# A change to a kernel

A Trainium2 kernel in raw Bass. Each change is traced through the code before it is run; then its result is given, and at the end why.

## The inputs

From the reference program:

~~~python
kernel_name = 'mk_seq_preln_d1_jaxref_r4_0ed402'
~~~

The reference program's inputs, by name, type and shape:

~~~text
L0_attn_x: float32 [4, 1024, 256]
L0_attn_Wq: float32 [256, 256]
L0_attn_bq: float32 [256]
L0_attn_Wk: float32 [256, 256]
L0_attn_bk: float32 [256]
L0_attn_Wv: float32 [256, 256]
L0_attn_bv: float32 [256]
L0_attn_Wo: float32 [256, 256]
L0_attn_bo: float32 [256]
L0_ffn_norm_weight: float32 [256]
L0_ffn_gate_weight: bfloat16 [8, 256]
L0_ffn_gate_bias: bfloat16 [8]
L0_ffn_mlp1_weight: bfloat16 [8, 512, 256]
L0_ffn_mlp1_bias: bfloat16 [8, 512]
L0_ffn_mlp2_weight: bfloat16 [8, 256, 256]
L0_ffn_mlp2_bias: bfloat16 [8, 256]
~~~

## The kernel

This version passes the check below. Parts that the changes do not touch are left out, as marked.

~~~python
from contextlib import ExitStack
import concourse.bass as bass
from concourse import mybir
FP32 = mybir.dt.float32
FP32R = mybir.dt.float32r
BF16 = mybir.dt.bfloat16
INT32 = mybir.dt.int32
ALU = mybir.AluOpType
ACT = mybir.ActivationFunctionType
AX_X = mybir.AxisListType.X
P = 128
B, L, E = 4, 1024, 256
H, HD = 16, 16
NE, TOPK, FI = 8, 2, 256
LIMIT, ALPHA, EPS = 7.0, 1.702, 1e-5
CT = E // P
TT = L // P
HG = 4
NG = H // HG
KT = L // P
STEPS = NG * KT
C = 512
NCH = L // C
TC = C // P
NF = 2 * NE
SROWS = 6 * HD
MROWS = 2
VW = HD + 1
SCALE = HD ** -0.5
SAFE_SCORE = 60.0
PRODUCTS = ((0, 3), (1, 2), (2, 1))
def looped(value):
    return not isinstance(value, int)
def block_kernel(nc, x, wqk, bqk, wv, bv, wo, bo, nw, gate, gate_b, w1, b1, w2, b2, rope, ident_in, heads_in, rank_in, ones_in,
                 out, safe_score=SAFE_SCORE):
    AT = {"x_next": 8, "stats1": 1, "rstd1": 1, "xn": 4, "xT0": 7, "xT1": 8, "qk0": 10, "qk1": 12, "qk2": 22,
          "qk3": 30, "rope": 2, "part1": 3, "length": 5, "part2": 7, "part3": 10, "v0": 37, "v1": 42, "gmax": 1,
          "guard": 4, "flag": 6, "x1_in": 0, "x1_b": 11, "wo0": 13, "wo1": 14, "stats2": 15, "rstd2": 16, "xc": 17, "ss":
          18, "ms": 18, "rrms": 20, "nf": 22, "nfT": 24, "logits": 26, "gates1": 26, "etop": 27, "gates2": 28,
# ... lines 40 to 42 left out
    PREP = {}
    POST = {}
    EXPERTS = {}
    def place(table, half, *stages):
        table.setdefault(divmod(half, 2), []).extend(stages)
    for st in ("x_next", "stats1", "rstd1", "xn"):
# ... lines 49 to 55 left out
        for st in ("rope", "part1", "length", "part2", "part3"):
            place(PREP, h + AT[st], (st, a))
    for st in ("gmax", "guard", "flag"):
        place(PREP, h + AT["length"] + AT[st], (st, 0))
    for st in ("x1_in", "x1_b", "stats2", "rstd2", "xc", "ss", "ms", "rrms", "nf", "nfT", "logits", "gates1", "etop",
               "gates2", "combT"):
# ... lines 62 to 72 left out
        h, after = (FFN0 + (i * 3 // 2 * 2 if PAIRED else 3 * i) for i in (f, f + 1))
        for st, off in (("tanh", TANH), ("hidden", HIDDEN), ("w2", W2AT), ("lo", LO)):
            place(EXPERTS, (after + off - 2) if off >= 2 else h + off, (st, f))
    h = FFN0 + ((NF + LAG - 1) * 3 // 2 * 2 if PAIRED else 3 * (NF + LAG - 1)) + 1
    FINAL = h // 2
    place(EXPERTS, h, ("final", 0))
    ORDER = ("down", "tanh", "hidden", "w2", "lo", "up", "final")
    for l in EXPERTS.values():
        l.sort(key=lambda e: (ORDER.index(e[0]), e[1]))
    HEAD = [("stats1", 0, 0), ("rstd1", 0, 0), ("xn", 0, 0), ("x_in", 0, 1), ("early", 0, 0), ("xT", 0, 0), ("xT", 1, 0)]
    for i in range(4 * NCH + 2):
        tile = [(j % 4, j // 4) for j in (i, i - 1, i - 2)]
        if i < 4 * NCH:
# ... lines 86 to 90 left out
        if i == 0:
            HEAD += [("stats1", 0, 1), ("rstd1", 0, 1)]
        if i == 1:
            HEAD += [("xn", 0, 1), ("x_next", 0, 1)]
        if i == 2:
            HEAD += [("weights", 0, 0)]
        if i % 4 == 3:
            HEAD += [("v", 0, i // 4), ("v", 1, i // 4)]
        if i == 3:
            HEAD += [("xT", 0, 1), ("xT", 1, 1)]
        if 1 <= i <= 4 * NCH:
            HEAD += [("part1", *tile[1])]
        if i < 4 * NCH:
            HEAD += [("sum", *tile[0])]
    HEAD += [("gmax", 0, 1), ("guard", 0, 1), ("flag", 0, 1)]
    HEAD_BANKS = 4
    FILLS = ("xT", "qk", "v", "length", "guard", "wo", "nfT", "logits", "combT", "b2")
    PREP_FILLS = sum(st in FILLS and st != "guard" for l in PREP.values() for st, _ in l)
    POST_FILLS = sum(st in FILLS for l in POST.values() for st, _ in l)
    class Beside:
        def at(self, base, b, n, prep, post):
            self.n, self.last = base, None
            if looped(base) or base:
                for step in range(STEPS):
                    for half in range(2):
                        for _ in self.stages(b, n, step, half, prep, post, False):
                            pass
                self.n = base
# ... lines 119 to 135 left out
        def head(self):
            made = []
            for st, a, n in HEAD:
                k = (self.n, made[-HEAD_BANKS] if len(made) >= HEAD_BANKS else None, True)
                if st in FILLS:
                    made.append((st, a, n))
                    self.n, self.last = self.n + 1, made[-1]
                yield st, a, 0, n, k
    ctx = ExitStack()
    with ctx:
        def sb(name, shape, dt):
            return ctx.enter_context(nc.sbuf_tensor(name, shape, dt))
        def ps(name, shape, dt):
            return ctx.enter_context(nc.psum_tensor(name, shape, dt))
        def sem(name):
            return ctx.enter_context(nc.semaphore(name))
        def scratch(name, shape, dt):
            return nc.dram_tensor(name, shape, dt, kind="Internal").ap()
        q_scr = scratch("q_scr", (B, NCH, 3, E, C), BF16)
        k_scr = scratch("k_scr", (B, 3, E, L), BF16)
        m_scr = scratch("m_scr", (B, MROWS, H, L), BF16)
        o_scr = scratch("o_scr", (B * NCH, NG, P, C), FP32)
        rec_scr = scratch("rec_scr", (B * NCH, NG, HG, C), FP32)
        wqk_sb = sb("wqk_sb", [P, CT, 2 * E], FP32)
        bqk_sb = sb("bqk_sb", [P, 4], FP32)
        wv_sb = sb("wv_sb", [P, CT, E], FP32)
        bv_sb = sb("bv_sb", [P, E], FP32)
        wo_sb = sb("wo_sb", [P, CT, E], FP32)
        bo_sb = sb("bo_sb", [P, E], FP32)
# ... lines 165 to 177 left out
        rank = sb("rank", [P, NE], FP32)
        half_pow = sb("half_pow", [P, TC], FP32)
        X = sb("X", [P, TC, E], FP32)
        xn = sb("xn", [P, TC, E], FP32)
        xnT = sb("xnT", [P, CT, C], FP32)
        qb = sb("qb", [P, 2, C], FP32)
        sw = sb("sw", [P, 2, C], FP32)
        rot = sb("rot", [P, 2, C], FP32)
# ... lines 186 to 188 left out
        V = sb("V", [P, KT, H, VW], FP32)
        Qs = sb("Qs", [P, 2, HG, C], BF16)
        Ks = sb("Ks", [P, 2, HG, L], BF16)
        probs = sb("probs", [P, 2, HG * C], FP32)
        O = sb("O", [P, 2, C], FP32)
        Op = sb("Op", [P, CT, C], FP32)
        rec_b = sb("rec_b", [P, C], FP32)
        sums_c = sb("sums_c", [P, 16], FP32)
        rec_c = sb("rec_c", [P, 16], FP32)
        Mt = sb("Mt", [H, MROWS, L], BF16)
        mx = sb("mx", [P, TT, H], FP32)
        X1s = sb("X1s", [P, 2, TC, E], FP32)
        xc = sb("xc", [P, 2, TC, E], BF16)
        nf = sb("nf", [P, TC, E], BF16)
        x2b = sb("x2b", [P, TC, E], BF16)
        nfT = sb("nfT", [P, CT, C], BF16)
        acc = sb("acc", [P, TC, E], FP32)
        combT = sb("combT", [2 * NE, C], FP32R)
# ... lines 207 to 214 left out
        act_sb = sb("act_sb", [P, 2, C], FP32)
        st1, st2 = sb("st1", [P, TC, 6], FP32), sb("st2", [P, TC, 6], FP32)
        mv1, mv2 = sb("mv1", [P, TC, 2], FP32), sb("mv2", [P, TC, 2], FP32)
        var1, rstd1, var2, rstd2, ss, ms, rrms, top1, top2, pickm, dtop, etop, w_1, w_2 = (
            sb(n, [P, TC], FP32) for n in ("var1", "rstd1", "var2", "rstd2", "ss", "ms", "rrms", "top1", "top2",
                                           "pickm", "dtop", "etop", "w_1", "w_2"))
# ... lines 221 to 230 left out
        S = ps("S", [P, 2, 2 * C], FP32)
        OP = ps("OP", [P, C], FP32)
        A = ps("A", [P, C], FP32)
        BB = ps("BB", [P, C], FP32)
        D = ps("D", [P, C], FP32)
        c_ld, c_late, c_set, c_set2, passed = (sem(n) for n in ("c_ld", "c_late", "c_set", "c_set2", "passed"))
        d_full = sem("d_full")
        x_ld, stat1, aggr1, var1_s, rstd1_s, xn_s, xnT_s = (
            sem(n) for n in ("x_ld", "stat1", "aggr1", "var1_s", "rstd1_s", "xn_s", "xnT_s"))
# ... lines 240 to 245 left out
        ex_mm, ex_red, ex_t, m_set, m_w, m_zero = (sem(n) for n in ("ex_mm", "ex_red", "ex_t", "m_set", "m_w", "m_zero"))
# ... lines 247 to 258 left out
        cb_s, fo_s, x2_s, out_w = sem("cb_s"), sem("fo_s"), sem("x2_s"), sem("out_w")
        N_LOADS, N_LATE = 6, 12
        N_CONST_SET2 = 5
        STACK = 16 * (2 * len(PRODUCTS) + 1)
        EX_STACK = 16 * 2 * len(PRODUCTS)
        GATES1, GATING = 13, 18
        PAIRS = 2 * STEPS
        x_v = x.rearrange("b (n t p) c -> (b n) p t c", p=P, t=TC)
        out_v = out.rearrange("b (n t p) c -> (b n) p t c", p=P, t=TC)
        def bank_of(filling):
            k, _, ahead = filling
            return (D, A, BB, OP)[k % HEAD_BANKS] if ahead else D
        def in_head(u):
            return not looped(u) and u < NCH
        def alone(u):
            return not looped(u) and u == B * NCH - 1
        def expert_banks(u, i):
            if alone(u):
                s_banks = [S[:, k // 2, C * (k % 2):C * (k % 2 + 1)] for k in range(4)]
                return (A[:, :], s_banks[0])[i % 2], (BB[:, :], s_banks[1])[i % 2], s_banks[2 + i % 2]
            return A[:, :], BB[:, :], D[:, :]
        def wait_apart(engine, *waits):
            for signal, value in waits:
                engine.wait_ge(signal, value)
                engine.sem_inc(passed, 1)
        FILLED0 = NCH * PREP_FILLS + 1
        FILLED1 = FILLED0 + NCH * PREP_FILLS + 1 + POST_FILLS
        LOOP_FILLS = NCH * (PREP_FILLS + POST_FILLS) + 1
# ... lines 287 to 294 left out
            def body(b, prep, base):
                beside.at(base, b - 1, NCH - 1, True, looped(b) or b >= 1)
                for n in range(NCH):
                    w = NCH * b + n
                    for s in range(STEPS):
                        def aside(place):
                            for now in beside.stages(b, n, s, place, prep, looped(b) or w >= 1, looped(b) or w >= 2):
                                stage(*now)
                        attend(b, n, s, prep, aside)
                if prep:
                    turn(b + 1)
# ... lines 306 to 318 left out
        def _(sp):
# ... lines 320 to 333 left out
            def stack(b, n, g, signal, shifts):
# ... lines 335 to 343 left out
                if shifts:
                    sp.dma_start(Qs[SROWS:SROWS + MROWS, g % 2, :, :],
                                 m_scr[b, :, HG * g:HG * (g + 1), C * n:C * (n + 1)]).then_inc(signal, 16)
            def flag_of(b):
                return sp.value_load(exact_flag[0:1, bass.ds(b, 1)], min_val=0, max_val=1)
            def stage(st, a, bb, n, filling):
                k, bank = filling[0], bank_of(filling)
                u = NCH * bb + n
                if st == "weights":
                    sp.wait_ge(c_set2, N_CONST_SET2)
                    for i in range(B):
                        sp.dma_start(m_scr[i].rearrange("r h t -> h r t"), Mt[:, :, :]).then_inc(m_zero, 16)
                elif st == "x_in" or st == "x_next" and u + 1 < B * NCH:
                    of = u if st == "x_in" else u + 1
                    if of:
                        sp.wait_ge(xn_s, TC * of)
                    sp.dma_start(X[:, :, :], x_v[bass.ds(of, 1)].rearrange("o p t c -> (o p) t c")).then_inc(x_ld, 16)
                elif st == "part3":
                    sp.wait_ge(qk_p3, 4 * u + a + 1)
                    ch = slice(P * (a % 2), P * (a % 2 + 1))
                    to = q_scr[bb, n, :, ch, :] if a < 2 else k_scr[bb, :, ch, C * n:C * (n + 1)]
                    sp.dma_start(to.rearrange("a p t -> p a t"), parts[:, a % 2, :, :]).then_inc(scr_w[a % 2], 16)
                elif st == "x1_in":
                    if looped(bb) or bb:
                        sp.wait_ge(acc_s, 2 * u)
                    sp.dma_start(X1s[:, n, :, :], x_v[bass.ds(u, 1)].rearrange("o p t c -> (o p) t c")).then_inc(x1_ld, 16)
                elif st == "final":
                    sp.wait_ge(x2_s, 2 * (u + 1))
                    sp.dma_start(out_v[bass.ds(u, 1)].rearrange("o p t c -> (o p) t c"), acc[:, :, :]).then_inc(out_w, 16)
            def output_way(b, n, g, kt, place):
                u = NCH * b + n
                G = NG * u + g
                if (kt, place) == (0, 1):
                    sp.wait_ge(o_ev, G + 1)
                    sp.dma_start(o_scr[bass.ds(u, 1), g].rearrange("o p t -> (o p) t"), O[:, g % 2, :]).then_inc(o_w, 16)
                if (kt, place) == (1, 1):
                    wait_apart(sp, (o_w, 16 * (G + 1)))
# ... lines 381 to 453 left out
        def _(pe):
            mm = nc.tensor.matmul
            def read_of(st, a, u):
                return {"xT": (xnT_s, 2 * u + a + 1), "qk": (qk_b, 4 * u + a + 1), "length": (nrm_red, 4 * u + a + 1),
                        "guard": (nsqa_s, u // NCH + 1), "v": (vn_s, 2 * u + a + 1), "wo": (x1_s, 2 * u + a + 1), "nfT": (nfT_s, u + 1),
                        "down": (m2_ev, 2 * (NF * u + a + 1)), "logits": (gating, GATING * u + 1), "combT": (combT_s, u + 1), "b2": (acc_s, 2 * u + a + 1)}[st]
            def stage(st, a, bb, n, filling):
# ... lines 461 to 464 left out
                if st == "weights":
                    pe.wait_ge(c_late, 16 * N_LATE)
                elif st == "early":
                    pe.wait_ge(c_set, 4)
                elif st == "xT":
                    pe.wait_ge(xn_s, TC * (u + 1))
                    for t in range(TC):
                        last = nc.tensor.transpose(bank[:, P * t:P * (t + 1)], xn[:, t, P * a:P * (a + 1)], ident[:, :])
                    last.then_inc(d_full, 1)
                elif st == "qk":
                    pe.wait_ge(xnT_s, 2 * (u + 1))
                    for c in range(CT):
                        last = mm(bank[:, :], wqk_sb[:, c, P * a:P * (a + 1)], xnT[:, c, :], start=c == 0, stop=c == CT - 1)
                    last.then_inc(d_full, 1)
                elif st == "length":
                    pe.wait_ge(qk_sq, 4 * u + a + 1)
                    mm(bank[:, :], same_head[:, :], sq[:, :], start=True, stop=True).then_inc(d_full, 1)
                elif st == "guard" and n == NCH - 1:
                    pe.wait_ge(nsq_s, bb + 1)
                    for t in range(2):
                        last = nc.tensor.transpose(bank[0:1, P * t:P * (t + 1)], nsq2[:, t:t + 1], ident[:, :])
                    last.then_inc(d_full, 1)
                elif st == "v":
                    for t in range(2):
                        for c in range(CT):
                            last = mm(bank[:, E * t:E * (t + 1)], xnT[:, c, P * (2 * a + t):P * (2 * a + t + 1)], wv_sb[:, c, :],
                                      start=c == 0, stop=c == CT - 1)
                    last.then_inc(d_full, 1)
                elif st == "wo":
                    pe.wait_ge(on_s, 2 * (u + 1))
                    for t in range(2):
                        tok = P * (2 * a + t)
                        for c in range(CT):
                            last = mm(bank[:, E * t:E * (t + 1)], Op[:, c, tok:tok + P], wo_sb[:, c, :],
                                      start=c == 0, stop=c == CT - 1)
                    last.then_inc(d_full, 1)
                elif st == "nfT":
                    pe.wait_ge(nf_s, TC * (u + 1))
                    for c in range(CT):
                        for t in range(TC):
                            last = nc.tensor.transpose(bank[:, :].bitcast(BF16)[:, C * c + P * t:C * c + P * (t + 1)],
                                                       nf[:, t, P * c:P * (c + 1)], identb[:, :])
                    last.then_inc(d_full, 1)
                elif st == "logits":
                    pe.wait_ge(nfT_s, u + 1)
# ... lines 510 to 570 left out
            def scores(b, n, s, j2):
                g, kt = divmod(s, KT)
                u = NCH * b + n
                if j2 == 0 and kt == 0:
                    pe.wait_ge(st_ld[g % 2], STACK * (2 * u + g // 2 + 1))
                if s or n or looped(b) or b:
                    pe.wait_ge(exp_done, PAIRS * u + 2 * s + j2 - 1)
                for i in range(2):
                    j = 2 * j2 + i
                    last = mm(S[:, j2, C * i:C * (i + 1)], Ks[0:SROWS + MROWS, g % 2, j, P * kt:P * (kt + 1)],
                              Qs[0:SROWS + MROWS, g % 2, j, :], start=True, stop=True)
                last.then_inc(s_done, 1)
            def values(b, n, s):
                g, kt = divmod(s, KT)
                u = NCH * b + n
                pe.wait_ge(exp_done, PAIRS * u + 2 * (s + 1))
                if n == 0 and g == 0:
                    pe.wait_ge(v_s, KT * b + kt + 1)
                if kt == 0 and (g or n or looped(b) or b):
                    pe.wait_ge(o_ev, NG * u + g)
                for j in range(HG):
                    last = mm(OP[32 * j:32 * j + VW, :], V[:, kt, HG * g + j, :], probs[:, s % 2, C * j:C * (j + 1)],
                              start=kt == 0, stop=kt == KT - 1)
                last.then_inc(av_done, 1)
            def attend(b, n, s, prep, aside, place=None):
                if aside is None:
                    return
                after = (b, n, s + 1) if s + 1 < STEPS else (b, n + 1, 0) if n + 1 < NCH else None
                if after:
                    scores(*after, 0)
                aside(0)
                if after:
                    scores(*after, 1)
                values(b, n, s)
                aside(1)
            def turn(b):
# ... lines 607 to 632 left out
                scores(b, 0, 0, 1)
            pe.wait_ge(c_ld, 16 * N_LOADS)
            run(pe, Beside(), stage, attend, lambda: pe.wait_ge(c_set2, N_CONST_SET2), turn)
        @block.scalar
        def _(act):
            def stage(st, a, bb, n, filling):
                k, bank = filling[0], bank_of(filling)
                u = NCH * bb + n
                if st == "xT" and a == 0:
                    act.wait_ge(d_full, k + 1)
                    nc.scalar.copy(xnT[:, 0, :], bank[:, :]).then_inc(xnT_s, 1)
                elif st == "qk":
                    act.wait_ge(d_full, k + 1)
                    if looped(u) or u or a >= 2:
                        act.wait_ge(qk_sw, 4 * u + a - 1)
                        act.wait_ge(qk_cos, 4 * u + a - 1)
                    nc.scalar.activation(qb[:, a % 2, :], bank[:, :], ACT.Identity, bias=bqk_sb[:, a:a + 1]).then_inc(qk_b, 1)
                elif st == "part1":
                    act.wait_ge(qk_rot, 4 * u + a + 1)
                    if looped(u) or u or a >= 2:
                        act.wait_ge(scr_w[a % 2], 32 * u + 16 * (a // 2))
                    nc.scalar.copy(parts[:, a % 2, 0, :], rot[:, a % 2, :]).then_inc(qk_p1, 1)
                    if looped(u) or u or a:
                        act.wait_ge(nrm_red, 4 * u + a)
                    nc.scalar.activation(sq[:, :], rot[:, a % 2, :], ACT.Square).then_inc(qk_sq, 1)
                elif st == "part2":
                    act.wait_ge(qk_r1, 4 * u + a + 1)
                    nc.scalar.copy(parts[:, a % 2, 1, :], sw[:, a % 2, :]).then_inc(qk_p2, 1)
                elif st == "ss":
                    for t in range(TC):
                        act.wait_ge(xc_s, TC * u + t + 1)
                        if t:
                            act.wait_ge(ss_s, TC * u + t)
                        nc.scalar.activation(sqs[:, :], xc[:, n, t, :], ACT.Square, accum_out=ss[:, t:t + 1]).then_inc(ss_s, 1)
                elif st == "nfT":
                    act.wait_ge(d_full, k + 1)
                    nc.scalar.copy(nfT[:, :, :].rearrange("p c t -> p (c t)"), bank[:, :].bitcast(BF16)).then_inc(nfT_s, 1)
                elif st == "etop":
                    act.wait_ge(dtop_s, u + 1)
                    nc.scalar.activation(etop[:, :], dtop[:, :], ACT.Exp).then_inc(etop_s, 1)
                elif st == "hidden" and alone(u):
                    upper_half(a, u)
                elif st == "tanh":
                    act.wait_ge(g_s, NF * u + a + 1)
                    if looped(u) or u or a >= 2:
                        act.wait_ge(act_s, NF * u + a - 1)
                    nc.scalar.activation(th_sb[:, a % 2, :], g_sb[:, a % 2, :], ACT.Tanh, scale=ALPHA / 2).then_inc(th_s, 1)
                    e, it = divmod(a, 2)
                    if it == 1 and (looped(u) or e + 2 < NE or u + 1 < B * NCH):
                        wait_apart(act, (m1_mm, 4 * NE * u + 4 * (e + 1)), (w2_s, NE * u + e + 1))
                        load_expert((e + 2) % NE)
            def upper_half(a, u):
                e, it = divmod(a, 2)
                act.wait_ge(act_s, NF * u + a + 1)
                if e >= 2:
                    act.wait_ge(m2_mm, NF * u + 2 * (e - 1))
                nc.scalar.copy(act_hi[:, e % 2, it, :], act_sb[:, a % 2, :]).then_inc(hi_s, 1)
            def load_expert(e):
                act.dma_start(W1[:, e % 2, :, :], w1[e]).then_inc(w1_ld[e % 2], 16)
                act.dma_start(W2b[:, e % 2, :], w2[e]).then_inc(w2_ld[e % 2], 16)
            def exps(b, n, s, j2):
                u = NCH * b + n
                act.wait_ge(s_done, PAIRS * u + 2 * s + j2 + 1)
                if j2 == 0 and (s >= 2 or n or looped(b) or b):
                    act.wait_ge(av_done, STEPS * u + s - 1)
                nc.scalar.activation(probs[:, s % 2, 2 * C * j2:2 * C * (j2 + 1)], S[:, j2, :], ACT.Exp,
                                     scale=SCALE).then_inc(exp_done, 1)
            def take_output(b, n, g):
                G = NG * (NCH * b + n) + g - 1
                act.wait_ge(av_done, KT * (G + 1))
                if looped(G) or G >= 2:
                    act.wait_ge(o_w, 16 * (G - 1))
                nc.scalar.copy(O[:, (g - 1) % 2, :], OP[:, :]).then_inc(o_ev, 1)
            def attend(b, n, s, prep, aside, place=None):
# ... lines 707 to 720 left out
                aside(1)
            act.wait_ge(c_ld, 16 * N_LOADS)
            for slot in range(2):
                load_expert(slot)
            run(act, Beside(), stage, attend, lambda: None, lambda b: None)
        @block.gpsimd
        def _(pool):
            tt = nc.gpsimd.tensor_tensor
            def stage(st, a, bb, n, filling):
                k, bank = filling[0], bank_of(filling)
                u = NCH * bb + n
                if st == "early":
                    pool.wait_ge(c_ld, 16 * N_LOADS)
                elif st == "rstd1":
                    pool.wait_ge(var1_s, u + 1)
                    tt(rstd1[:, :], var1[:, :], half_pow[:, :], ALU.pow).then_inc(rstd1_s, 1)
                elif st == "rope":
                    cols, q = slice(C * n, C * (n + 1)), a % 2
                    if not in_head(u):
                        pool.wait_ge(qk_b, 4 * u + a + 1)
                        pool.wait_ge(qk_r1, 4 * u + a - 1)
                        pool.wait_ge(qk_sq, 4 * u + a - 1)
                        tt(rot[:, q, :], qb[:, q, :], cos_sb[:, cols], ALU.mult).then_inc(qk_cos, 1)
                    pool.wait_ge(qk_sw, 4 * u + a + 1)
                    tt(sw[:, q, :], sw[:, q, :], sin_sb[:, cols], ALU.mult).then_inc(qk_sin, 1)
                    if not in_head(u):
                        pool.wait_ge(qk_cos, 4 * u + a + 1)
                        pool.wait_ge(qk_sin, 4 * u + a + 1)
                        tt(rot[:, q, :], rot[:, q, :], sw[:, q, :], ALU.add).then_inc(qk_rot, 1)
                elif st == "length":
                    pool.wait_ge(qk_p1, 4 * u + a + 1)
                    tt(sw[:, a % 2, :], rot[:, a % 2, :], parts[:, a % 2, 0, :], ALU.subtract).then_inc(qk_r1, 1)
                elif st == "x1_b":
                    wait_apart(pool, (x1_ld, 16 * (u + 1)))
                    tt(X1s[:, n, :, :], X1s[:, n, :, :], bo_sb[:, None, :].to_broadcast([P, TC, E]), ALU.add).then_inc(x1_b, 1)
                elif st == "rstd2":
                    pool.wait_ge(var2_s, u + 1)
                    tt(rstd2[:, :], var2[:, :], half_pow[:, :], ALU.pow).then_inc(rstd2_s, 1)
                elif st == "rrms":
                    pool.wait_ge(ms_s, u + 1)
                    tt(rrms[:, :], ms[:, :], half_pow[:, :], ALU.pow).then_inc(rrms_s, 1)
                elif st == "w2":
                    e, it = divmod(a, 2)
                    if it == 0:
                        wait_apart(pool, (w2_ld[e % 2], 16 * (4 * u + e // 2 + 1)))
                        if looped(u) or u or e >= 2:
                            wait_apart(pool, (m2_mm, NF * u + 2 * (e - 1)))
                        nc.gpsimd.tensor_scalar(W2[:, e % 2, :], W2b[:, e % 2, :], 1.0, 1.0, ALU.mult, ALU.mult).then_inc(w2_s, 1)
                elif st == "lo":
                    e, it = divmod(a, 2)
                    if looped(u) or u or e >= 2:
                        pool.wait_ge(m2_mm, NF * u + 2 * (e - 1))
                    pool.wait_ge(hi_s, NF * u + a + 1)
                    tt(act_lo[:, e % 2, it, :], act_sb[:, a % 2, :], act_hi[:, e % 2, it, :].bitcast(FP32),
                       ALU.subtract).then_inc(lo_s, 1)
            def attend(b, n, s, prep, aside, place=None):
                g, kt = divmod(s, KT)
                if kt == 5 and place in (None, 0) and g % 2 == 0 and s < STEPS \
                        and not (isinstance(b, int) and b == 0 and n == 0 and g == 0):
                    u, c = (NCH * b + n, 0) if g else (NCH * b + n - 1, 1)
                    if b is not B or g == 0:
                        pool.wait_ge(rec_r, 64 * (NG * u + 2 * (c + 1)))
                        pool.wait_ge(o_r, 64 * (NG * u + 2 * (c + 1)))
                        tt(Op[:, c, :], Op[:, c, :], rec_b[:, :], ALU.mult).then_inc(on_s, 1)
                if aside is not None:
                    aside(0)
                    aside(1)
            pool.wait_ge(c_set, 1)
            run(pool, Beside(), stage, attend, lambda: pool.wait_ge(c_late, 16 * N_LATE), lambda b: None)
        @block.vector
        def _(dve):
            v = nc.vector
            def norm_stats(src, st, mv, var, stat_s, aggr_s, var_s, u):
                for t in range(TC):
                    v.bn_stats(st[:, t, :], src[:, t, :]).then_inc(stat_s, 1)
                for t in range(TC):
                    wait_apart(dve, (stat_s, TC * u + t + 1))
                    v.bn_aggr(mv[:, t, :], st[:, t, :]).then_inc(aggr_s, 1)
                dve.wait_ge(aggr_s, TC * (u + 1))
                v.tensor_scalar(var[:, :], mv[:, :, 1], EPS, None, ALU.add).then_inc(var_s, 1)
            def stage(st, a, bb, n, filling):
                k, bank = filling[0], bank_of(filling)
                u = NCH * bb + n
                if st == "early":
                    v.memset(V[:, :, :, HD:VW], 1.0).then_inc(c_set, 1)
                    dve.wait_ge(c_ld, 16 * N_LOADS)
                    v.tensor_copy(same_head[:, :], same_head_f[:, :]).then_inc(c_set, 1)
                elif st == "weights":
                    dve.wait_ge(c_late, 16 * N_LATE)
                    v.memset(Mt[:, :, :], 0.0).then_inc(c_set2, 1)
                    v.tensor_copy(identb[:, :], ident[:, :]).then_inc(c_set2, 1)
                    v.tensor_copy(b1f[:, :, 0, :], b1_sb[:, :, 0, :]).then_inc(c_set2, 1)
                    v.tensor_scalar(b1f[:, :, 1, :], b1_sb[:, :, 1, :], 1.0, None, ALU.add).then_inc(c_set2, 1)
                    v.tensor_copy(b2f[:, :], b2_sb[:, :]).then_inc(c_set2, 1)
                    dve.wait_ge(c_set2, N_CONST_SET2)
                elif st == "stats1":
                    dve.wait_ge(x_ld, 16 * (u + 1))
                    norm_stats(X, st1, mv1, var1, stat1, aggr1, var1_s, u)
                elif st == "xn":
                    dve.wait_ge(rstd1_s, u + 1)
                    for t in range(TC):
                        v.tensor_scalar(xn[:, t, :], X[:, t, :], mv1[:, t, 0:1], rstd1[:, t:t + 1],
                                        ALU.subtract, ALU.mult).then_inc(xn_s, 1)
                elif st == "xT" and a == 1:
                    dve.wait_ge(d_full, k + 1)
                    v.tensor_copy(xnT[:, 1, :], bank[:, :]).then_inc(xnT_s, 1)
                elif st == "rope":
                    wait_apart(dve, (qk_b, 4 * u + a + 1), *([(qk_p3, 4 * u + a - 1)] if looped(u) or u or a >= 2 else []))
                    v.stream_shuffle(sw[:, a % 2, :], qb[:, a % 2, :], [r ^ HG for r in range(32)]).then_inc(qk_sw, 1)
                    if in_head(u):
                        dve.wait_ge(qk_b, 4 * u + a + 1)
# ... lines 832 to 835 left out
                elif st == "sum":
                    dve.wait_ge(qk_cos, 4 * u + a + 1)
                    dve.wait_ge(qk_sin, 4 * u + a + 1)
                    v.tensor_tensor(rot[:, a % 2, :], rot[:, a % 2, :], sw[:, a % 2, :], ALU.add).then_inc(qk_rot, 1)
                elif st == "part3":
                    dve.wait_ge(qk_p2, 4 * u + a + 1)
                    v.tensor_tensor(parts[:, a % 2, 2, :], sw[:, a % 2, :], parts[:, a % 2, 1, :], ALU.subtract).then_inc(qk_p3, 1)
                elif st == "length":
                    t, hf = divmod(a, 2)
                    dve.wait_ge(d_full, k + 1)
                    v.reduce_max(nsq[:, t, 2 * hf + n:2 * hf + n + 1], bank[:, :], AX_X).then_inc(nrm_red, 1)
                elif st == "gmax" and n == NCH - 1:
                    dve.wait_ge(nrm_red, 4 * (u + 1))
# ... lines 849 to 866 left out
                elif st == "wo":
                    dve.wait_ge(x1_b, u + 1)
                    dve.wait_ge(d_full, k + 1)
                    xh = X1s[:, n, 2 * a:2 * a + 2, :].rearrange("p t c -> p (t c)")
                    v.tensor_tensor(xh, bank[:, :], xh, ALU.add).then_inc(x1_s, 1)
                elif st == "stats2":
                    dve.wait_ge(x1_s, 2 * (u + 1))
                    norm_stats(X1s[:, n], st2, mv2, var2, stat2, aggr2, var2_s, u)
                elif st == "xc":
                    dve.wait_ge(rstd2_s, u + 1)
                    for t in range(TC):
                        v.tensor_scalar(xc[:, n, t, :], X1s[:, n, t, :], mv2[:, t, 0:1], rstd2[:, t:t + 1],
                                        ALU.subtract, ALU.mult).then_inc(xc_s, 1)
                elif st == "ms":
                    dve.wait_ge(ss_s, TC * (u + 1))
                    v.tensor_scalar(ms[:, :], ss[:, :], 1.0 / E, EPS, ALU.mult, ALU.add).then_inc(ms_s, 1)
                elif st == "nf":
                    dve.wait_ge(rrms_s, u + 1)
                    for t in range(TC):
                        v.scalar_tensor_tensor(nf[:, t, :], xc[:, n, t, :], rrms[:, t:t + 1], nw_sb[:, :],
                                               ALU.mult, ALU.mult).then_inc(nf_s, 1)
                elif st == "logits":
                    dve.wait_ge(d_full, k + 1)
                    v.tensor_tensor(lgb[:, :, :], bank[:, 0:TC * NE].rearrange("p (t e) -> p t e", e=NE),
                                    gate_b_sb[:, None, :].to_broadcast([P, TC, NE]), ALU.add).then_inc(gating, 1)
# ... lines 892 to 895 left out
                elif st == "combT":
                    dve.wait_ge(d_full, k + 1)
                    v.tensor_copy(combT[:, :], bank[0:2 * NE, :]).then_inc(combT_s, 1)
                elif st == "b2":
                    dve.wait_ge(d_full, k + 1)
                    if looped(u) or u:
                        dve.wait_ge(out_w, 16 * u)
                    v.tensor_copy(acc[:, 2 * a:2 * a + 2, :].rearrange("p t c -> p (t c)"), bank[:, :]).then_inc(acc_s, 1)
                elif st in ("up", "hidden", "down"):
                    expert(st, a, u)
                elif st == "final":
                    final(u, n)
            def chain(u, k):
                done = [k]
                def link(ins):
                    done[0] += 1
                    ins.then_inc(gating, 1)
                    dve.wait_ge(gating, GATING * u + done[0])
                    return done[0]
                return link
            def over_experts(x):
                return x[:, :, None].to_broadcast([P, TC, NE])
            def gates1(u):
                link = chain(u, 1)
                def first_of(onehot, logits, top):
                    link(v.reduce_max(top[:, :], logits, AX_X))
                    link(v.tensor_tensor(pick[:, :, :], logits, over_experts(top), ALU.is_equal))
                    link(v.tensor_tensor(pick[:, :, :], pick[:, :, :], rank[:, None, :].to_broadcast([P, TC, NE]), ALU.mult))
                    link(v.reduce_max(pickm[:, :], pick[:, :, :], AX_X))
                    return link(v.tensor_tensor(onehot[:, :, :], pick[:, :, :], over_experts(pickm), ALU.is_equal))
# ... lines 926 to 945 left out
            def expert(st, f, u):
# ... lines 947 to 966 left out
                if st == "hidden":
                    dve.wait_ge(th_s, n + 1)
                    v.scalar_tensor_tensor(th_sb[:, q, :], th_sb[:, q, :], 1.0, g_sb[:, q, :], ALU.add, ALU.mult).then_inc(t1_s, 1)
                    dve.wait_ge(t1_s, n + 1)
                    dve.wait_ge(l_s, n + 1)
                    if looped(u) or u or f >= 2:
                        dve.wait_ge(lo_s, n - 1)
                    v.scalar_tensor_tensor(act_sb[:, q, :], l_sb[:, q, :], 1.0 + LIMIT, th_sb[:, q, :],
                                           ALU.min, ALU.mult).then_inc(act_s, 1)
                    if not alone(u):
                        dve.wait_ge(act_s, n + 1)
                        if looped(u) or u or e >= 2:
                            dve.wait_ge(m2_mm, NF * u + 2 * (e - 1))
                        v.tensor_copy(act_hi[:, e % 2, it, :], act_sb[:, q, :]).then_inc(hi_s, 1)
            def final(u, n):
                accv, x1v = (t[:, :, :].rearrange("p t c -> p (t c)") for t in (acc, X1s[:, n]))
                cb, xcv = (t[:, :, :].rearrange("p t c -> p (t c)") for t in (x2b, xc[:, n]))
                dve.wait_ge(m2_ev, 2 * NF * (u + 1))
                v.tensor_copy(cb, accv).then_inc(cb_s, 1)
                dve.wait_ge(cb_s, u + 1)
                v.tensor_tensor(cb, cb, xcv, ALU.add).then_inc(fo_s, 1)
                dve.wait_ge(fo_s, u + 1)
                for hf in range(2):
                    r = slice(C * hf, C * (hf + 1))
                    v.tensor_tensor(accv[:, r], x1v[:, r], cb[:, r], ALU.add).then_inc(x2_s, 1)
            def move_v(b, kt):
                if looped(b) or b >= 0:
                    dve.wait_ge(av_done, NCH * STEPS * b + NCH * STEPS - KT + kt + 1)
                dve.wait_ge(vn_s, 4 * (b + 2))
                v.tensor_copy(V[:, kt, :, 0:HD], Vn[:, kt, :, :]).then_inc(v_s, 1)
            def attend(b, n, s, prep, aside, place=None):
                g, kt = divmod(s, KT)
                first = isinstance(b, int) and b == 0 and n == 0 and g == 0
                if b is not B or g == 0:
                    G = NG * (NCH * b + n) + g - 1
# ... lines 1002 to 1070 left out
def kernel(**inputs):
# ... lines 1072 to 1076 left out
    for name, a in {**layouts(_np, inputs), **constants(_np)}.items():
        a = _np.ascontiguousarray(a)
        arrays[f"in_{name}"] = a
        args[name] = nc.dram_tensor(f"in_{name}", a.shape, mybir.dt.from_np(a.dtype), kind="ExternalInput").ap()
    args["out"] = nc.dram_tensor("out_0", (B, L, E), FP32, kind="ExternalOutput").ap()
# ... lines 1082 to 1085 left out
~~~

## The check

Each version is built for the chip and then run in the instruction-level simulator with its race detector on. The run must end, and the outputs must be finite and agree with the reference within bounds. A version can fail by a data race, a semaphore race, a deadlock, NaN or inf, wrong values, a read of memory that it has not written, or a refusal by the build. The simulator fills memory that was never written with NaN and refuses most reads of bytes that still belong to an earlier tile. The race detector takes semaphore waits and drains, with what follows from them, as order. Queue order serves between TensorE's matmuls and transposes, except in the row-tile case below; on another engine it does not order a compute instruction's write after an earlier compute instruction's read, whatever the distance. It also counts as data races, when nothing orders them, two engines on one PSUM bank and 32-partition quadrant, reads included; two matmuls from different row tiles of one tiling mode into one bank and quadrant; and two Pool instructions in which different Q7 cores both read or both write the same 16 partitions, the cores being counted from each operand's start partition. A wait on an engine's compute instruction covers its earlier compute instructions. Most reads of SBUF or PSUM bytes last written under another tensor's name are refused, padding included.

## Change 1, to the kernel above

~~~diff
--- before.py
+++ after.py
@@ -33,7 +33,7 @@
     return not isinstance(value, int)
 def block_kernel(nc, x, wqk, bqk, wv, bv, wo, bo, nw, gate, gate_b, w1, b1, w2, b2, rope, ident_in, heads_in, rank_in, ones_in,
                  out, safe_score=SAFE_SCORE):
-    AT = {"x_next": 8, "stats1": 1, "rstd1": 1, "xn": 4, "xT0": 7, "xT1": 8, "qk0": 10, "qk1": 12, "qk2": 22,
+    AT = {"x_next": 12, "stats1": 1, "rstd1": 1, "xn": 4, "xT0": 7, "xT1": 9, "qk0": 10, "qk1": 12, "qk2": 22,
           "qk3": 30, "rope": 2, "part1": 3, "length": 5, "part2": 7, "part3": 10, "v0": 37, "v1": 42, "gmax": 1,
           "guard": 4, "flag": 6, "x1_in": 0, "x1_b": 11, "wo0": 13, "wo1": 14, "stats2": 15, "rstd2": 16, "xc": 17, "ss":
           18, "ms": 18, "rrms": 20, "nf": 22, "nfT": 24, "logits": 26, "gates1": 26, "etop": 27, "gates2": 28,
@@ -79,7 +79,7 @@
     ORDER = ("down", "tanh", "hidden", "w2", "lo", "up", "final")
     for l in EXPERTS.values():
         l.sort(key=lambda e: (ORDER.index(e[0]), e[1]))
-    HEAD = [("stats1", 0, 0), ("rstd1", 0, 0), ("xn", 0, 0), ("x_in", 0, 1), ("early", 0, 0), ("xT", 0, 0), ("xT", 1, 0)]
+    HEAD = [("stats1", 0, 0), ("rstd1", 0, 0), ("xn", 0, 0), ("x_in", 0, 1), ("early", 0, 0), ("split", 0, 0), ("xT", 0, 0), ("xT", 1, 0)]
     for i in range(4 * NCH + 2):
         tile = [(j % 4, j // 4) for j in (i, i - 1, i - 2)]
         if i < 4 * NCH:
@@ -91,13 +91,15 @@
         if i == 0:
             HEAD += [("stats1", 0, 1), ("rstd1", 0, 1)]
         if i == 1:
-            HEAD += [("xn", 0, 1), ("x_next", 0, 1)]
+            HEAD += [("xn", 0, 1)]
         if i == 2:
-            HEAD += [("weights", 0, 0)]
+            HEAD += [("weights", 0, 0), ("split", 1, 0)]
         if i % 4 == 3:
             HEAD += [("v", 0, i // 4), ("v", 1, i // 4)]
         if i == 3:
             HEAD += [("xT", 0, 1), ("xT", 1, 1)]
+        if i == 4:
+            HEAD += [("x_next", 0, 1)]
         if 1 <= i <= 4 * NCH:
             HEAD += [("part1", *tile[1])]
         if i < 4 * NCH:
@@ -156,9 +158,9 @@
         m_scr = scratch("m_scr", (B, MROWS, H, L), BF16)
         o_scr = scratch("o_scr", (B * NCH, NG, P, C), FP32)
         rec_scr = scratch("rec_scr", (B * NCH, NG, HG, C), FP32)
-        wqk_sb = sb("wqk_sb", [P, CT, 2 * E], FP32)
+        wqk_h, wqk_l = sb("wqk_h", [P, CT, 2 * E], FP32R), sb("wqk_l", [P, CT, 2 * E], FP32R)
         bqk_sb = sb("bqk_sb", [P, 4], FP32)
-        wv_sb = sb("wv_sb", [P, CT, E], FP32)
+        wv_h, wv_l = sb("wv_h", [P, CT, E], FP32R), sb("wv_l", [P, CT, E], FP32R)
         bv_sb = sb("bv_sb", [P, E], FP32)
         wo_sb = sb("wo_sb", [P, CT, E], FP32)
         bo_sb = sb("bo_sb", [P, E], FP32)
@@ -178,8 +180,8 @@
         rank = sb("rank", [P, NE], FP32)
         half_pow = sb("half_pow", [P, TC], FP32)
         X = sb("X", [P, TC, E], FP32)
-        xn = sb("xn", [P, TC, E], FP32)
-        xnT = sb("xnT", [P, CT, C], FP32)
+        xn = X
+        xnT_h, xnT_l = sb("xnT_h", [P, CT, C], FP32R), sb("xnT_l", [P, CT, C], FP32R)
         qb = sb("qb", [P, 2, C], FP32)
         sw = sb("sw", [P, 2, C], FP32)
         rot = sb("rot", [P, 2, C], FP32)
@@ -190,17 +192,19 @@
         Qs = sb("Qs", [P, 2, HG, C], BF16)
         Ks = sb("Ks", [P, 2, HG, L], BF16)
         probs = sb("probs", [P, 2, HG * C], FP32)
+        wqk_sb = probs[:, 0, 0:CT * 2 * E].rearrange("p (c n) -> p c n", c=CT)
+        wv_sb = probs[:, 1, 0:CT * E].rearrange("p (c n) -> p c n", c=CT)
         O = sb("O", [P, 2, C], FP32)
         Op = sb("Op", [P, CT, C], FP32)
         rec_b = sb("rec_b", [P, C], FP32)
         sums_c = sb("sums_c", [P, 16], FP32)
         rec_c = sb("rec_c", [P, 16], FP32)
-        Mt = sb("Mt", [H, MROWS, L], BF16)
+        Mt = sw[0:H, :, :].bitcast(BF16)
         mx = sb("mx", [P, TT, H], FP32)
         X1s = sb("X1s", [P, 2, TC, E], FP32)
         xc = sb("xc", [P, 2, TC, E], BF16)
         nf = sb("nf", [P, TC, E], BF16)
-        x2b = sb("x2b", [P, TC, E], BF16)
+        x2b = nf
         nfT = sb("nfT", [P, CT, C], BF16)
         acc = sb("acc", [P, TC, E], FP32)
         combT = sb("combT", [2 * NE, C], FP32R)
@@ -233,6 +237,7 @@
         A = ps("A", [P, C], FP32)
         BB = ps("BB", [P, C], FP32)
         D = ps("D", [P, C], FP32)
+        w_hi, w_lo, xnT_hs = sem("w_hi"), sem("w_lo"), sem("xnT_hs")
         c_ld, c_late, c_set, c_set2, passed = (sem(n) for n in ("c_ld", "c_late", "c_set", "c_set2", "passed"))
         d_full = sem("d_full")
         x_ld, stat1, aggr1, var1_s, rstd1_s, xn_s, xnT_s = (
@@ -265,6 +270,8 @@
         PAIRS = 2 * STEPS
         x_v = x.rearrange("b (n t p) c -> (b n) p t c", p=P, t=TC)
         out_v = out.rearrange("b (n t p) c -> (b n) p t c", p=P, t=TC)
+        def x_of(u):
+            return X1s[:, 1, :, :] if in_head(u) and u else X[:, :, :]
         def bank_of(filling):
             k, _, ahead = filling
             return (D, A, BB, OP)[k % HEAD_BANKS] if ahead else D
@@ -352,12 +359,15 @@
                 if st == "weights":
                     sp.wait_ge(c_set2, N_CONST_SET2)
                     for i in range(B):
-                        sp.dma_start(m_scr[i].rearrange("r h t -> h r t"), Mt[:, :, :]).then_inc(m_zero, 16)
-                elif st == "x_in" or st == "x_next" and u + 1 < B * NCH:
-                    of = u if st == "x_in" else u + 1
-                    if of:
-                        sp.wait_ge(xn_s, TC * of)
-                    sp.dma_start(X[:, :, :], x_v[bass.ds(of, 1)].rearrange("o p t c -> (o p) t c")).then_inc(x_ld, 16)
+                        sp.dma_start(m_scr[i].rearrange("r h t -> h r t"), act_sb[0:H, :, :].bitcast(BF16)).then_inc(m_zero, 16)
+                elif st == "x_in":
+                    to = x_of(u)
+                    if u:
+                        sp.wait_ge(stat1, TC * u)
+                    sp.dma_start(to, x_v[bass.ds(u, 1)].rearrange("o p t c -> (o p) t c")).then_inc(x_ld, 16)
+                elif st == "x_next" and u + 1 < B * NCH:
+                    sp.wait_ge(xnT_s, 2 * (u + 1))
+                    sp.dma_start(x_of(u + 1), x_v[bass.ds(u + 1, 1)].rearrange("o p t c -> (o p) t c")).then_inc(x_ld, 16)
                 elif st == "part3":
                     sp.wait_ge(qk_p3, 4 * u + a + 1)
                     ch = slice(P * (a % 2), P * (a % 2 + 1))
@@ -472,9 +482,13 @@
                         last = nc.tensor.transpose(bank[:, P * t:P * (t + 1)], xn[:, t, P * a:P * (a + 1)], ident[:, :])
                     last.then_inc(d_full, 1)
                 elif st == "qk":
+                    if u == 0 and a == 0:
+                        pe.wait_ge(w_lo, 1)
                     pe.wait_ge(xnT_s, 2 * (u + 1))
                     for c in range(CT):
-                        last = mm(bank[:, :], wqk_sb[:, c, P * a:P * (a + 1)], xnT[:, c, :], start=c == 0, stop=c == CT - 1)
+                        for i, (w, xt) in enumerate(((wqk_h, xnT_h), (wqk_h, xnT_l), (wqk_l, xnT_h))):
+                            last = mm(bank[:, :], w[:, c, P * a:P * (a + 1)], xt[:, c, :],
+                                      start=c == 0 and i == 0, stop=c == CT - 1 and i == 2)
                     last.then_inc(d_full, 1)
                 elif st == "length":
                     pe.wait_ge(qk_sq, 4 * u + a + 1)
@@ -485,10 +499,14 @@
                         last = nc.tensor.transpose(bank[0:1, P * t:P * (t + 1)], nsq2[:, t:t + 1], ident[:, :])
                     last.then_inc(d_full, 1)
                 elif st == "v":
+                    if u == 0 and a == 0:
+                        pe.wait_ge(w_lo, 2)
                     for t in range(2):
+                        tok = P * (2 * a + t)
                         for c in range(CT):
-                            last = mm(bank[:, E * t:E * (t + 1)], xnT[:, c, P * (2 * a + t):P * (2 * a + t + 1)], wv_sb[:, c, :],
-                                      start=c == 0, stop=c == CT - 1)
+                            for i, (xt, w) in enumerate(((xnT_h, wv_h), (xnT_h, wv_l), (xnT_l, wv_h))):
+                                last = mm(bank[:, E * t:E * (t + 1)], xt[:, c, tok:tok + P], w[:, c, :],
+                                          start=c == 0 and i == 0, stop=c == CT - 1 and i == 2)
                     last.then_inc(d_full, 1)
                 elif st == "wo":
                     pe.wait_ge(on_s, 2 * (u + 1))
@@ -638,9 +656,13 @@
             def stage(st, a, bb, n, filling):
                 k, bank = filling[0], bank_of(filling)
                 u = NCH * bb + n
-                if st == "xT" and a == 0:
+                if st == "split":
+                    act.wait_ge(*((c_late, 16 * N_LATE) if a else (c_ld, 16 * N_LOADS)))
+                    full, high = ((wqk_sb, wqk_h), (wv_sb, wv_h))[a]
+                    nc.scalar.copy(high[:, :, :], full[:, :, :]).then_inc(w_hi, 1)
+                elif st == "xT":
                     act.wait_ge(d_full, k + 1)
-                    nc.scalar.copy(xnT[:, 0, :], bank[:, :]).then_inc(xnT_s, 1)
+                    nc.scalar.copy(xnT_h[:, a, :], bank[:, :]).then_inc(xnT_hs, 1)
                 elif st == "qk":
                     act.wait_ge(d_full, k + 1)
                     if looped(u) or u or a >= 2:
@@ -731,6 +753,12 @@
                 u = NCH * bb + n
                 if st == "early":
                     pool.wait_ge(c_ld, 16 * N_LOADS)
+                elif st == "split":
+                    if a:
+                        pool.wait_ge(c_late, 16 * N_LATE)
+                    full, high, low = ((wqk_sb, wqk_h, wqk_l), (wv_sb, wv_h, wv_l))[a]
+                    pool.wait_ge(w_hi, a + 1)
+                    tt(low[:, :, :], full[:, :, :], high[:, :, :].bitcast(FP32), ALU.subtract).then_inc(w_lo, 1)
                 elif st == "rstd1":
                     pool.wait_ge(var1_s, u + 1)
                     tt(rstd1[:, :], var1[:, :], half_pow[:, :], ALU.pow).then_inc(rstd1_s, 1)
@@ -807,7 +835,7 @@
                     v.tensor_copy(same_head[:, :], same_head_f[:, :]).then_inc(c_set, 1)
                 elif st == "weights":
                     dve.wait_ge(c_late, 16 * N_LATE)
-                    v.memset(Mt[:, :, :], 0.0).then_inc(c_set2, 1)
+                    v.memset(act_sb[:, :, :], 0.0).then_inc(c_set2, 1)
                     v.tensor_copy(identb[:, :], ident[:, :]).then_inc(c_set2, 1)
                     v.tensor_copy(b1f[:, :, 0, :], b1_sb[:, :, 0, :]).then_inc(c_set2, 1)
                     v.tensor_scalar(b1f[:, :, 1, :], b1_sb[:, :, 1, :], 1.0, None, ALU.add).then_inc(c_set2, 1)
@@ -815,16 +843,21 @@
                     dve.wait_ge(c_set2, N_CONST_SET2)
                 elif st == "stats1":
                     dve.wait_ge(x_ld, 16 * (u + 1))
-                    norm_stats(X, st1, mv1, var1, stat1, aggr1, var1_s, u)
+                    norm_stats(x_of(u), st1, mv1, var1, stat1, aggr1, var1_s, u)
                 elif st == "xn":
                     dve.wait_ge(rstd1_s, u + 1)
+                    source = x_of(u)
+                    if u == 1:
+                        dve.wait_ge(xnT_s, 2)
                     for t in range(TC):
-                        v.tensor_scalar(xn[:, t, :], X[:, t, :], mv1[:, t, 0:1], rstd1[:, t:t + 1],
+                        v.tensor_scalar(xn[:, t, :], source[:, t, :], mv1[:, t, 0:1], rstd1[:, t:t + 1],
                                         ALU.subtract, ALU.mult).then_inc(xn_s, 1)
-                elif st == "xT" and a == 1:
-                    dve.wait_ge(d_full, k + 1)
-                    v.tensor_copy(xnT[:, 1, :], bank[:, :]).then_inc(xnT_s, 1)
+                elif st == "xT":
+                    dve.wait_ge(xnT_hs, 2 * u + a + 1)
+                    v.tensor_tensor(xnT_l[:, a, :], bank[:, :], xnT_h[:, a, :].bitcast(FP32), ALU.subtract).then_inc(xnT_s, 1)
                 elif st == "rope":
+                    if n == 0 and bb and a < 2:
+                        dve.wait_ge(m_w, 16 * bb)
                     wait_apart(dve, (qk_b, 4 * u + a + 1), *([(qk_p3, 4 * u + a - 1)] if looped(u) or u or a >= 2 else []))
                     v.stream_shuffle(sw[:, a % 2, :], qb[:, a % 2, :], [r ^ HG for r in range(32)]).then_inc(qk_sw, 1)
                     if in_head(u):
@@ -882,6 +915,8 @@
                     v.tensor_scalar(ms[:, :], ss[:, :], 1.0 / E, EPS, ALU.mult, ALU.add).then_inc(ms_s, 1)
                 elif st == "nf":
                     dve.wait_ge(rrms_s, u + 1)
+                    if u:
+                        dve.wait_ge(x2_s, 2 * u)
                     for t in range(TC):
                         v.scalar_tensor_tensor(nf[:, t, :], xc[:, n, t, :], rrms[:, t:t + 1], nw_sb[:, :],
                                                ALU.mult, ALU.mult).then_inc(nf_s, 1)
@@ -969,6 +1004,8 @@
                     v.scalar_tensor_tensor(th_sb[:, q, :], th_sb[:, q, :], 1.0, g_sb[:, q, :], ALU.add, ALU.mult).then_inc(t1_s, 1)
                     dve.wait_ge(t1_s, n + 1)
                     dve.wait_ge(l_s, n + 1)
+                    if n < 2:
+                        dve.wait_ge(m_zero, 16 * B)
                     if looped(u) or u or f >= 2:
                         dve.wait_ge(lo_s, n - 1)
                     v.scalar_tensor_tensor(act_sb[:, q, :], l_sb[:, q, :], 1.0 + LIMIT, th_sb[:, q, :],
~~~

### Trace

1. The hunks, in order.
- `AT`: `x_next` 8→12, `xT1` 8→9.
- `HEAD`: `split` 0 goes before `xT`, `split` 1 after `weights`, and `x_next` moves from i=1 to i=4.
- `wqk`, `wv` and `xnT` become FP32R high and low pairs. The FP32 weights become views of `probs`.
- `xn = X`, `Mt` is a view of `sw`, `x2b = nf`.
- New semaphores: `w_hi`, `w_lo`, `xnT_hs`.
- `x_of(u)` puts chunk 1 in `X1s[:, 1]`.
- SP: zeros are sent from `act_sb`; `x_in` waits on `stat1`, `x_next` on `xnT_s`.
- PE: three products in `qk` and `v`, with `w_lo` waits.
- ACT: `split`, and both high halves of `xT`. Pool: low halves of the weights.
- DVE: memset of `act_sb`, `xn` from `source`, low halves of `xT`, and new waits in `xn`, `rope`, `nf` and `hidden`.

2. Space per partition. `wqk` grows 4096 B, `wv` 2048 and `xnT` 4096. `xn` frees 4096, `Mt` 4096 and `x2b` 2048. The net is 10240 − 10240 = 0 B, so the total does not move.

3. Shapes and operands. `probs[:, 0, 0:1024]` becomes [128, 2, 512] and `probs[:, 1, 0:512]` becomes [128, 2, 256]. `sw[0:16].bitcast(BF16)` is [16, 2, 1024], the old `Mt` shape, and so is the `act_sb` view. Pool's new `tt` has only SBUF operands. DVE's new subtraction has one PSUM input, `bank`, and one SBUF input; the Trainium skill allows one PSUM tensor input for VectorE. The FP32R output with the high part bitcast to FP32 has the form of the existing `lo` stage. In `qk`, start occurs only at c=0, i=0 and stop at c=1, i=2: six matmuls, one group. In `v`, group t=0 ends before t=1 starts, so clearing the bank's bits harms nothing.

4. Are the weights in `probs` overwritten too soon? ACT copies `full`, increments `w_hi`; Pool waits `w_hi >= a + 1`, reads `full` and increments `w_lo`. PE waits `w_lo` 1 before its first `qk` and 2 before its first `v`. ACT's first `exps` waits `s_done >= 1`, signalled by PE scores after the head. Both reads of both views therefore precede the overwrite. The loads themselves are left out; before the change, head `qk` had only `c_ld` and `v` came after `c_late`, the same waits `split` uses. Closed.

5. Head, chunk 0. DVE stats wait `x_ld` 16. `xn` writes `X` in place: could it overtake bn_stats reads? `stat1` is waited before aggregation, then `var1_s`, Pool, `rstd1_s`. Closed. PE transposes after `xn_s` 4; ACT writes `xnT_h` after `d_full`; DVE waits `xnT_hs` 1 and 2, then increments `xnT_s` to 2. ACT and DVE read the bank one after the other, and PE's `read_of` waits for `xnT_s`, the later reader.

6. Head, chunk 1. `x_in` waits `stat1 >= 4` and loads `X1s[:, 1]`. It formerly waited `xn_s`, which also protected `mv1` and `rstd1` from chunk 1's statistics. Does `bn_aggr` now race with the chunk 0 `xn` reads on the same engine? In `HEAD` both `xT` stages precede `("stats1", 0, 1)`, and DVE's `wait_ge(xnT_hs, 1)` follows ACT, `d_full`, and PE's wait for `xn_s` 4. The write is ordered. Pool's `rstd1` write follows `var1_s` 2, later still. `x_ld` 16 also cannot mix with the second load, which is issued after `stat1` 4. Then `xn` for u=1 waits `xnT_s` 2 before overwriting `X`, so PE's reads and the old writes are done.

7. `x_next` at i=4 waits `xnT_s >= 4`, supplied by `xT` at i=3, then loads chunk 2 into `X`. PE's reads of `xn` are over. Does it hold SP up fatally? `part1` a=2 at i=3 needs the first `part3` DMA; the exact `part3` places are among left-out lines, but `part1`'s tile is i−1 and the third tile is i−2, so that DMA is issued at i=2 and the next at i=3. No cycle is seen.

8. `x1_in` for u=1 has no `acc_s` wait while bb=0, and writes `X1s[:, 1]`. SP has already waited `xnT_s` 4, which follows DVE's reads of that slot and the completed chunk 1 load. Closed by the same `x_next` wait.

9. Middle trip, u=2. `xT` at 7 and 9, `qk0` at 10 waiting `xnT_s` 6, `x_next` at 12 waiting 6. Producers come earlier in the table. `xnT_h` for u+1 is written only after `d_full` of a fill behind `v(u)`; DVE's older read of `xnT_h` precedes PE's `qk` through `xnT_s`. For the last chunk, `u + 1 < B * NCH` gives 8 < 8, so nothing is loaded.

10. `act_sb` zeros: memset, `c_set2` 5, four DMAs, `m_zero` 64. The first `hidden` writes, n=0 and 1, wait `m_zero` 16·4. That covers both slots. The DMA reads bytes written under `act_sb`. Closed.

11. `Mt` on `sw`. Slot 0 holds row 0 and slot 1 row 1, and `rope` with n=0, a<2 waits `m_w >= 16 * bb`. After bb turns that count fits one increment per turn. The body of `turn`, and whether the quiet branch also counts, are left out; also unseen is the wait between `part3`'s reads of `sw` and the exact path's write. This stays a residual risk.

12. `x2b = nf`. `nf(u)` waits `x2_s` 2u, so `final(u-1)` has finished with the buffer; `final(u)` follows `m2_ev`, hence PE's transposes of `nf(u)`. Could DVE meet `nf(u)` before its own `final(u-1)` and hang? `final` sits at FFN0 + 49 halves when LAG is 1, and `nf` at offset 22. FFN0 and LAG are left out. Should FFN0 lie a few halves past `gates2` at 28, the final wraps modulo 64 to below 22. The margin is narrow and not provable here.

13. The new comparisons `u == 0`, `u == 1`, `n < 2` would see an expression if the loop is a device loop. `run` is left out.

14. The printed lines show no fault. The riskiest new accesses are the in-place `xn` on `X`, closed by the `xnT_s` waits, and the shared `nf`, ordered by `x2_s` with its place unseen. The forecast is a pass, with a small remainder for a hang at `nf` or a race on `sw`.

Verdict before the run: it passes the check (chance of passing: 80 in 100).

### Result

The version passed the check. It also gave the right result on a Trainium2 chip.

## Why change 1 passed

A near version failed with a semaphore race:

~~~text
SemaphoreRace: SP (I-71) increments semaphore 109:x_ld from 16 to 32 and is not ordered after DVE (I-14046)'s wait for it >= 16, which can be met by SP (I-52) (incremented it to 16) and also by this update: on hardware the wait may pass after either.
~~~

From that version to this one:

~~~diff
--- before.py
+++ after.py
@@ -363,4 +363,6 @@
                 elif st == "x_in":
                     to = x_of(u)
+                    if u:
+                        sp.wait_ge(stat1, TC * u)
                     sp.dma_start(to, x_v[bass.ds(u, 1)].rearrange("o p t c -> (o p) t c")).then_inc(x_ld, 16)
                 elif st == "x_next" and u + 1 < B * NCH:
@@ -914,4 +916,6 @@
                 elif st == "nf":
                     dve.wait_ge(rrms_s, u + 1)
+                    if u:
+                        dve.wait_ge(x2_s, 2 * u)
                     for t in range(TC):
                         v.scalar_tensor_tensor(nf[:, t, :], xc[:, n, t, :], rrms[:, t:t + 1], nw_sb[:, :],
~~~

The easiest place to break was the second input load. Chunk 1 now goes to `X1s[:, 1]`, so data reuse no longer calls for the old `sp.wait_ge(xn_s, TC * of)`. That wait also kept the two increments of `x_ld` apart.

The near version let SP issue the second load with no wait. Its message says that the increment of `x_ld` from 16 to 32 is not ordered after DVE's wait for 16, likely the `stats1` wait of chunk 0. The rule behind the message: a wait must not be one that a later increment can also meet when that increment is ordered neither after the wait nor after the increments that the wait counted. The Trainium skill's DMA page gives the chip side: with two DMAs in flight on one semaphore, engine completions of the second can fill the count of the first.

Here `sp.wait_ge(stat1, TC * u)` gives 4. DVE makes those four `bn_stats` increments only after `dve.wait_ge(x_ld, 16 * (u + 1))` has passed at 16. The third load is held by `xnT_s >= 4`, which follows the wait for 32 through statistics, `xn` and transposes.

The trace in hindsight. The forecast was right. Step 6 decided it: the second load "is issued after stat1 4", so the `x_ld` wait for 16 is over by then. The recount holds: 10240 B added and freed, six matmuls in a `qk` group, 64 for `m_zero`, 64 halves per chunk.

Step 7 rested partly on left-out `part3` places, step 11 on left-out `turn` lines and step 12 on unseen `FFN0` and a supposed `LAG`. The pass in the check settles the doubt about a hang at `nf` for this version; the printed lines still do not show why.

To carry over. When a load moves to a fresh buffer and its reuse wait is dropped or weakened, check that something still orders its increment, for every earlier wait on the same semaphore, after that wait or after the increments that the wait counted.
